# A change to a kernel

A Trainium2 kernel in raw Bass. Each change is traced through the code before it is run; then its result is given, and at the end why.

## The inputs

From the reference program:

~~~python
kernel_name = 'mk_flamingo_gated_d1_seqx_r4_a3a7af'
~~~

The reference program's inputs, by name, type and shape:

~~~text
x: float32 [16, 256, 256]
ctx_1024: float32 [16, 256, 256]
g_xattn: float32 [1]
g_ffn: float32 [1]
L0_xattn_wq: float32 [256, 256]
L0_xattn_wk: float32 [256, 256]
L0_xattn_wv: float32 [256, 256]
L0_ffn_Wg: float32 [8, 256]
L0_ffn_W1: float32 [8, 704, 256]
L0_ffn_W2: float32 [8, 704, 256]
L0_ffn_W3: float32 [8, 256, 704]
~~~

## The kernel

This version passes the check below. Parts that the changes do not touch are left out, as marked.

~~~python
from contextlib import ExitStack
import numpy as np
import concourse.bass as bass
from concourse import mybir
ALU = mybir.AluOpType
ACT = mybir.ActivationFunctionType
F32 = mybir.dt.float32
BF16 = mybir.dt.bfloat16
F16 = mybir.dt.float16
I32 = mybir.dt.int32
U32 = mybir.dt.uint32
AX_X = mybir.AxisListType.X
P = 128
EPS = 1e-5
TOP_K = 2
ONE = 1 << 23
XN_EXP = 11
def gated_cross_attention_and_experts(nc, x, ctxT, g_xattn, g_ffn, wqT, wkT, wv, WgT, W1T, W2T, W3T, out):
    B, S, D = x.shape
    E = WgT.shape[1]
    H = W3T.shape[0]
    T = B * S
    KD = D // P
    KT = S // P
    NT = T // P
    KF = H // P
    HL = H - KF * P
    KH = KF + 1
    KM = 2 * KF + 1
    HM = KF * P
    HB = H // 2
    HEAD = 31
    ROW = D + 16
    W_AT, ID_AT = D, D + E
    RING = 8
    REGION = T + P
    MOE_TILES = (TOP_K * T + E * (P - 1)) // P
    BANK = 512
    ARENA = 6656
    COUNTED = B - 6
    ROWS = 4
    EARLY = 16
    LATE = MOE_TILES - EARLY
    PEELED = 12
# ... lines 45 to 48 left out
    PARTS = [(0, 0), (1, 0), (0, 1)]
    CONSTS = 2
    UNROLL = 8
# ... lines 52 to 58 left out
    xs = nc.dram_tensor("rows_by_expert", (E * REGION, ROW), F32, kind="Internal").ap()
    with ExitStack() as ctx:
        def sb(name, shape, dt=F32):
            return ctx.enter_context(nc.sbuf_tensor(name, shape, dt))
        def sem(name):
            return ctx.enter_context(nc.semaphore(name))
        psum = ctx.enter_context(nc.psum_tensor("psum", [P, 8, BANK], F32))
        bank = [psum[:, i, :] for i in range(8)]
        arena = ctx.enter_context(nc.sbuf_tensor("arena", [P, ARENA], F32))
        def carve(at, shape, rows=P):
            n = int(np.prod(shape))
            assert at + n <= ARENA
            names = " ".join("abcd"[:len(shape)])
            flat = arena[0:rows, at:at + n]
            if len(shape) == 1:
                return flat
            return flat.rearrange(f"p ({names}) -> p {names}", **dict(zip("abcd", shape)))
        w1 = [sb(f"w1_{n}", [P, KD, E * H], F16) for n in ("hi", "lo")]
        w2 = [sb(f"w2_{n}", [P, KD, E * H], F16) for n in ("hi", "lo")]
        w3 = [sb(f"w3_{n}", [P, KH, E * D], F16) for n in ("hi", "lo")]
        wg = [sb(f"wg_{n}", [P, KD, E], F16) for n in ("hi", "lo")]
        w12_in = sb("w12_in", [P, 2, KD, H])
        w3_in = sb("w3_in", [P, KH, D])
        ssq = sb("ssq", [P, 2])
        rt_ssq = sb("rt_ssq", [P, 1])
        rt_scale = sb("rt_scale", [P, 1], I32)
        rt_unscale = sb("rt_unscale", [P, 1], I32)
        rt_half = sb("rt_half", [P, 1], I32)
        halves = sb("halves", [P, 3, E], I32)
        w_scale = sb("w_scale", [P, 2], I32)
        w_unscale = sb("w_unscale", [P, 3, E], I32)
        wq_t = carve(5120, [KD, D])
        wk_t = carve(5632, [KD, D])
        wv_s = sb("wv_s", [P, KD, D])
        wg_s = sb("wg_s", [P, KD, E])
        qk = sb("qk", [P, KD, D])
        ident = sb("ident", [P, P])
        ident16 = sb("ident16", [P, P], F16)
        ones_f = sb("ones_f", [P, P])
        before = sb("before", [P, P], BF16)
        ones = sb("ones", [P, P], BF16)
# ... lines 100 to 106 left out
        gates = sb("gates", [P, 2])
        tanh_g = sb("tanh_g", [P, 2])
        silu_first = sb("silu_first", [P, 2])
        xa = sb("xa", [P, RING * KT, D])
        xn2r = sb("xn2r", [P, ROWS, KT, ROW])
        xn2f = carve(0, [KT, D])
# ... lines 113 to 115 left out
        mv2 = sb("mv2", [P, 2, KT, 2])
        var_eps = sb("var_eps", [P, 2, 2 * KT])
        rstd = sb("rstd", [P, 2, 2 * KT])
        shift = sb("shift", [P, 2, KT])
        wq_mean = sb("wq_mean", [P, KD])
        x_t = carve(3072, [KD, S])
        z_s = carve(3584, [KD, S])
# ... lines 123 to 126 left out
        sums = sb("sums", [P, 2, KT])
        rsum = sb("rsum", [P, KT])
        probs_t = carve(5632, [KT, S])
        xn2_t = carve(6144, [512]).bitcast(F16).rearrange("p (h c s) -> p h c s", h=2, c=KD)
        top8 = sb("top8", [P, KT, 8])
        idx8 = sb("idx8", [P, KT, 8], U32)
        hot = sb("hot", [P, KT, TOP_K, E])
        mask = sb("mask", [P, KT, E], BF16)
# ... lines 135 to 174 left out
        s_w = sem("s_w")
        s_gate = sem("s_gate")
        s_tanh = sem("s_tanh")
# ... lines 178 to 186 left out
        s_hi3 = sem("s_hi3")
        s_lo12 = sem("s_lo12")
        s_lo3 = sem("s_lo3")
        s_wg = sem("s_wg")
        s_rt_sq = sem("s_rt_sq")
        s_rt_ssq = sem("s_rt_ssq")
        s_rt_half = sem("s_rt_half")
        s_rt_scale = sem("s_rt_scale")
        s_pool = sem("s_pool")
        s_x2st = [sem(f"s_x2st{k}") for k in range(2)]
        s_xf = sem("s_xf")
        s_xh = sem("s_xh")
        s_shift = sem("s_shift")
        s_dummy = sem("s_dummy")
        s_x = [sem(f"s_x_{k}") for k in range(RING)]
        s_ctx = [sem(f"s_ctx{k}") for k in range(2)]
# ... lines 203 to 207 left out
        s_rstd = sem("s_rstd")
        s_xn2 = sem("s_xn2")
# ... lines 210 to 223 left out
        s_x2 = sem("s_x2")
        s_t2 = sem("s_t2")
        s_t2_copied = sem("s_t2_copied")
        s_rt = sem("s_rt")
        s_rcopy = sem("s_rcopy")
# ... lines 229 to 262 left out
        sc_ps = bank[3].rearrange("p (t s) -> p t s", t=KT)
        pt_ps = bank[4].rearrange("p (t s) -> p t s", t=KT)
        o_ps = bank[5].rearrange("p (t d) -> p t d", t=KT)
        t2_ps = bank[6].bitcast(F16).rearrange("p (h c s) -> p h c s", h=2, c=KD)
        rt_ps = bank[7][:, 0:KT * E]
        rank_ps = bank[7][:, 64:64 + KT * E]
        cnt_ps = bank[7][:, 128:128 + E]
        ssq_ps = bank[7][:, 192:194]
        rt_ssq_ps = bank[6][:, 0:1]
        g_ps = psum[:, 0:2, 0:HB]
        u_ps = psum[:, 2:4, 0:HB]
        y_ps = [bank[4 + k][:, 0:D] for k in range(2)]
        def at_least(eng, s, v):
            if not (isinstance(v, int) and v <= 0):
                eng.wait_ge(s, v)
# ... lines 278 to 284 left out
        def x_at(m):
            return KT * (m % RING)
        def live(m):
            return 0 <= m < B
# ... lines 289 to 370 left out
            def moe_step(i, j, k4, u, on):
                k = k4 % 2
                if on(i + 2):
                    wait_alone(sp, s_u, i + 1)
                    at = sp.value_load(row_i[0:1, bass.ds(i + 2, 1)], min_val=0, max_val=E * REGION - P)
                    rows = xs[bass.ds(at, P), 0:D].bitcast(F16)
                    sp.dma_start_transpose(xg_t[:, k].rearrange("p h c s -> p (h c) s"), rows).then_inc(s_xgt[k], 16)
                    wait_alone(sp, s_id, i + 1)
                    sp.dma_start(meta[:, k, :], xs[bass.ds(at, P), D:ROW]).then_inc(s_row[k], 16)
                if on(i):
                    wait_alone(sp, s_lo, i + 1)
                    wait_alone(sp, s_y, i - 1)
                    sp.dma_start_transpose(hid_t[k], hid_p[k]).then_inc(s_ht[k], 16)
                if isinstance(i, int) and PEELED - E // 2 <= i < PEELED:
                    for half in range(2):
                        pad(2 * (i - (PEELED - E // 2)) + half)
# ... lines 387 to 390 left out
        def _(pool):
# ... lines 392 to 406 left out
            pool.memset(done[:], 0.0)
            pool.memset(xn2r[:], 0.0)
            pool.wait_ge(s_pool, 5)
            pool.tensor_copy(ident16[:], ident[:])
            pool.iota(token[:], [[P, NT]], base=0, channel_multiplier=1)
            pool.iota(iota_e[:], [[1, E]], base=0, channel_multiplier=0, allow_small_or_imprecise_dtypes=True)
            pool.iota(region_of[:], [[REGION, E]], base=0, channel_multiplier=0, allow_small_or_imprecise_dtypes=True)
            pool.iota(iota_i[:], [[1, MOE_TILES]], base=0, channel_multiplier=0,
                      allow_small_or_imprecise_dtypes=True).then_inc(s_const, CONSTS)
            def deviations(n):
                k = n % 2
# ... lines 418 to 420 left out
                if live(n + 1):
                    pool.wait_ge(s_mv1, n + 2)
                at_least(pool, s_exp, min(n, B))
                if live(n - 2):
                    ins = pool.tensor_scalar(var_eps[:, k, 0:KT], mv2[:, k, :, 1], EPS, 2.0 ** (-2 * XN_EXP), ALU.add, ALU.mult)
                if live(n + 1):
                    ins = pool.tensor_scalar(var_eps[:, k, KT:2 * KT], mv1[:, 1 - k, :, 1], EPS, None, ALU.add)
                ins.then_inc(s_ve, 1)
                pool.wait_ge(s_ve, n + 2)
                pool.tensor_tensor(rstd[:, k, a:b], var_eps[:, k, a:b], neg_half[:, a:b], ALU.pow).then_inc(s_rstd, 1)
            def scatter(m):
                k = m % 2
                pool.wait_ge(s_slot, m + 1)
                for t in range(KT):
                    for c in range(TOP_K):
                        col = t * TOP_K + c
                        pool.indirect_dma_start(
                            out=xs[:, :], out_offset=bass.IndirectOffsetOnAxis(ap=slot_i[:, k, col:col + 1], axis=0),
                            in_=xn2r[:, m % ROWS, t, :], in_offset=None).then_inc(s_scat[k], 16)
            def low_rows(m):
                r = m % ROWS
                pool.wait_ge(s_xf, m + 1)
                pool.wait_ge(s_xh, m + 1)
                pool.tensor_tensor(xn2r[:, r, :, D // 2:D].bitcast(F16), xn2f,
                                   xn2r[:, r, :, 0:D // 2].bitcast(F16), ALU.subtract).then_inc(s_xn2, 1)
            for n in range(-1, B + 2):
                deviations(n)
                if live(n - 5):
                    scatter(n - 5)
                if live(n - 2):
                    low_rows(n - 2)
            scatter(B - 3)
            for k in range(2):
                pool.wait_ge(s_x2st[k], 16 * (B // 2))
            pool.wait_ge(s_dummy, 16)
# ... lines 456 to 476 left out
        def _(act):
            act.wait_ge(s_qk, 1)
            act.activation(qk[:], z_ps, ACT.Copy).then_inc(s_qk_copied, 1)
            def router_weights(n):
                if isinstance(n, int) and n == 0:
                    act.wait_ge(s_gate, 32)
                    act.activation(tanh_g[:], gates[:], ACT.Tanh).then_inc(s_tanh, 1)
                    act.wait_ge(s_w, 32)
                    act.activation(wg[0][:].bitcast(BF16), wg_s[:], ACT.Square, accum_out=rt_ssq[:]).then_inc(s_rt_sq, 1)
                    act.wait_ge(s_tanh, 1)
                if isinstance(n, int) and n == 1:
                    act.wait_ge(s_rt_scale, 1)
                    act.activation(wg[0][:], wg_s[:], ACT.Copy, scale=rt_scale[:].bitcast(F32)).then_inc(s_wg, 1)
            def copy_probs(m):
                act.wait_ge(s_pt, m + 1)
                act.activation(probs_t, pt_ps, ACT.Copy).then_inc(s_pt_copied, 1)
            def norm_rows(m):
                act.wait_ge(s_shift, m + 1)
                at_least(act, s_xn2, m)
                for t in range(KT):
                    ins = act.activation(xn2f[:, t, :], xa[:, x_at(m) + t, :], ACT.Identity,
                                         scale=rstd[:, m % 2, t:t + 1], bias=shift[:, m % 2, t:t + 1])
                ins.then_inc(s_xf, 1)
            def copy_rows(m):
                act.wait_ge(s_t2, m + 1)
                act.activation(xn2_t, t2_ps, ACT.Copy).then_inc(s_t2_copied, 1)
            def store_rows(m):
                act.wait_ge(s_x2, m + 1)
                at_least(act, s_x2st[m % 2], 16 * (m // 2))
                act.dma_start(out_v[m], xa[:, x_at(m):x_at(m) + KT, :]).then_inc(s_x2st[m % 2], 16)
            def exponents(m):
                k = m % 2
# ... lines 509 to 523 left out
                ins.then_inc(s_sq, 1)
            for n in range(-1, B):
                k, e = n % 2, n // 2
                router_weights(n)
                if live(n):
                    act.wait_ge(s_z, n + 1)
                    act.activation(z_s, z_ps, ACT.Copy).then_inc(s_z_copied, 1)
                    act.wait_ge(s_v, n + 1)
                    act.activation(v_s[:, k], v_ps, ACT.Copy, scale=tanh_g[:, 0:1]).then_inc(s_v_copied, 1)
                if live(n - 3):
                    copy_rows(n - 3)
                if live(n - 1):
                    copy_probs(n - 1)
                if live(n - 2):
                    norm_rows(n - 2)
                    store_rows(n - 2)
                if live(n):
                    act.wait_ge(s_scale, n + 1)
                    act.activation((w1, w2)[k][0][:, :, e * H:(e + 1) * H], w12_in[:, k], ACT.Copy,
                                   scale=w_scale[:, 0:1].bitcast(F32)).then_inc(s_hi12, 1)
                    exponents(n)
                if n == B - 1:
# ... lines 546 to 556 left out
            def gate(i, u):
                act.wait_ge(s_g, i + 1)
                at_least(act, s_hmul, i)
                act.activation(act_g, g_ps, ACT.Silu, scale=w_unscale[:, 0, bass.ds(expert[u], 1)].bitcast(F32)).then_inc(s_silu, 1)
            def high(i, j, k):
                act.wait_ge(s_hmul, i + 1)
                if not (isinstance(i, int) and i < 2):
                    act.wait_ge(s_ht[k], 16 * j)
                act.activation(hid_p[k][:, 0:H], hid.rearrange("p b h -> p (b h)"), ACT.Copy).then_inc(s_hi, 1)
            def moe_step(i, j, k4, u, on):
                k = k4 % 2
                at = i if isinstance(i, int) else None
                if at == 3:
                    copy_rows(B - 1)
                if on(i):
                    gate(i, u)
                    if at == 0:
                        copy_probs(B - 1)
                        copy_rows(B - 3)
                    if at == 1:
                        copy_rows(B - 2)
                    high(i, j, k)
                    if at == 0 or at == 1:
                        norm_rows(B - 2 + i)
                        store_rows(B - 2 + i)
                if on(i - 2):
                    act.wait_ge(s_y, i - 1)
                    act.wait_ge(s_wsum, i - 1)
                    if not (isinstance(i, int) and i < 4):
                        act.wait_ge(s_add[k], 16 * (j - 1))
                    w4 = (k4 + 2) % 4
                    act.activation(y_s[:, k, :], y_ps[k], ACT.Copy, scale=wsum[:, w4:w4 + 1]).then_inc(s_y_copied, 1)
            act.wait_ge(s_unit, 1)
            act.wait_ge(s_map, 1)
            over_moe_tiles(act, moe_step, lambda i, n: take_experts(act, held, expert, i, n), lambda: act.wait_ge(s_map, 2))
        @block.tensor
        def _(pe):
# ... lines 594 to 601 left out
            def turn(dst, src, rows, cols, ident=ident):
                for c in range(cols):
                    for t in range(rows):
                        ins = pe.transpose(dst[:, c, t * P:(t + 1) * P], src[:, t, c * P:(c + 1) * P], ident[:])
                return ins
            def product(dst, left, right):
                for t in range(2):
                    for c in range(2):
                        ins = pe.matmul(dst[:, t, :], left[:, c, t * P:(t + 1) * P], right[:, c, :],
                                        start=(c == 0), stop=(c == 1))
                return ins
            def turn_probs(m):
                pe.wait_ge(s_exp, m + 1)
                at_least(pe, s_pt_copied, m)
                turn(pt_ps, probs, KT, KT).then_inc(s_pt, 1)
            def rank(m):
                pe.wait_ge(s_rcopy, m + 1)
                pe.wait_ge(s_seen1, m + 1)
                pe.matmul(rank_ps, before[:], mask[:].rearrange("p t e -> p (t e)"), start=True, stop=False)
                pe.matmul(rank_ps, ones[:], seen[:, m % 2].rearrange("p t e -> p (t e)"),
                          start=False, stop=True).then_inc(s_rank, 1)
            def values(m):
                pe.wait_ge(s_pt_copied, m + 1)
                pe.wait_ge(s_v_copied, m + 1)
                at_least(pe, s_x2, m)
                product(o_ps, probs_t, v_s[:, m % 2]).then_inc(s_pv, 1)
            def turn_rows(m):
                pe.wait_ge(s_xn2, m + 1)
                at_least(pe, s_t2_copied, m)
                for h in range(2):
                    ins = turn(t2_ps[:, h], xn2r[:, m % ROWS, :, h * D // 2:(h + 1) * D // 2].bitcast(F16), KT, KD, ident16)
                ins.then_inc(s_t2, 1)
            def router(m):
                pe.wait_ge(s_t2_copied, m + 1)
                at_least(pe, s_rcopy, m)
                at_least(pe, s_place, m - 1)
                pe.wait_ge(s_wg, 2)
                for t in range(KT):
                    for q, (a, b) in enumerate(PARTS):
                        for c in range(KD):
                            ins = pe.matmul(rt_ps[:, t * E:(t + 1) * E], xn2_t[:, a, c, t * P:(t + 1) * P], wg[b][:, c, :],
                                            start=(q == 0 and c == 0), stop=(q == 2 and c == KD - 1))
                ins.then_inc(s_rt, 1)
            def count(m):
                pe.wait_ge(s_seen, m)
                pe.matmul(cnt_ps, ones[:], seen[:, m % 2, 0, :], start=True, stop=True).then_inc(s_cnt, 1)
            def weight_sum(u):
                pe.wait_ge(s_sq, u + 1)
                at_least(pe, s_half, u)
                w = 1 + u % 2
                pe.matmul(ssq_ps[:, 0:w], ones_f[:], ssq[:, 0:w], start=True, stop=True).then_inc(s_ssq, 1)
            for n in range(-1, B):
                k = n % 2
                if live(n):
# ... lines 656 to 661 left out
                    if n == 0:
                        pe.wait_ge(s_w, 32)
                    product(v_ps, ctx_s[:, k], wv_s).then_inc(s_v, 1)
                if n == 0:
                    pe.wait_ge(s_rt_sq, 1)
                    pe.matmul(rt_ssq_ps, ones_f[:], rt_ssq[:], start=True, stop=True).then_inc(s_rt_ssq, 1)
                if live(n - 3):
                    turn_rows(n - 3)
                if live(n - 1):
                    turn_probs(n - 1)
                if live(n):
                    pe.wait_ge(s_z_copied, n + 1)
                    pe.wait_ge(s_t1_copied, n + 1)
                    product(sc_ps, x_t, z_s).then_inc(s_sc, 1)
                if live(n - 3):
                    router(n - 3)
                if n == COUNTED + 4:
                    count(COUNTED)
                if live(n - 4):
                    rank(n - 4)
                if live(n):
                    weight_sum(n)
                if live(n - 1):
                    values(n - 1)
                if live(n + 1):
                    m = n + 1
                    pe.wait_ge(s_x[m % RING], 16 * (m // RING) + 16)
                    at_least(pe, s_t1_copied, m)
                    turn(t1_ps, xa[:, x_at(m):x_at(m) + KT, :], KT, KD).then_inc(s_t1, 1)
            pe.wait_ge(s_lo12, 2 * E)
            pe.wait_ge(s_map, 1)
            def to_hidden(ps, w, e, k):
                for b in range(2):
                    for q, (x_part, w_part) in enumerate(PARTS):
                        for c in range(KD):
                            ins = pe.matmul(ps[:, b, :], xg_t[:, k, x_part, c, :], w[w_part][:, c, bass.ds(e * H + b * HB, HB)],
                                            start=(q == 0 and c == 0), stop=(q == 2 and c == KD - 1))
                return ins
# ... lines 700 to 709 left out
            def moe_step(i, j, k4, u, on):
                k = k4 % 2
                at = i if isinstance(i, int) else None
                if on(i):
                    pe.wait_ge(s_xgt[k], 16 * j + 16)
                    at_least(pe, s_silu, i)
                    if at == 0:
                        pe.wait_ge(s_t1_copied, B)
                    to_hidden(g_ps, w1, expert[u], k).then_inc(s_g, 1)
                    if at == 0:
                        turn_probs(B - 1)
                        turn_rows(B - 3)
                        pe.wait_ge(s_v_copied, B)
                    if at == 2 or at == 3:
                        router(B - 4 + i)
                        rank(B - 5 + i)
                    if at == 4:
                        rank(B - 1)
                        count(B)
                    at_least(pe, s_hmul, i)
                    to_hidden(u_ps, w2, expert[u], k).then_inc(s_u, 1)
                    if at == 0:
                        router(B - 3)
                        rank(B - 4)
                        values(B - 1)
                    if at == 1:
                        turn_rows(B - 2)
                if on(i - 2):
                    if at == 2:
                        pe.wait_ge(s_lo3, E)
                    pe.wait_ge(s_ht[k], 16 * j)
                    at_least(pe, s_y_copied, i - 3)
                    if at == 3:
                        pe.wait_ge(s_x2, B)
                    parts = [(c, 0, c) for c in range(KH)] + [(c, 1, c) for c in range(KH)] + [(KH + c, 0, c) for c in range(KF)]
                    for q, (c, w_part, r) in enumerate(parts):
                        ins = pe.matmul(y_ps[k], hid_t[k][:, c, :], w3[w_part][:, r, bass.ds(expert[u - 2] * D, D)],
                                        start=(q == 0), stop=(q == len(parts) - 1))
                    ins.then_inc(s_y, 1)
                    if at == 2:
                        turn_rows(B - 1)
            over_moe_tiles(pe, moe_step, take, lambda: pe.wait_ge(s_map, 2))
        @block.vector
        def _(dve):
            dve.wait_ge(s_const, CONSTS)
            def scales(half_exp, ssq_at, scale_at, s_h, s_s, n):
                dve.tensor_scalar(half_exp, ssq_at.bitcast(I32), 24, None, ALU.logical_shift_right).then_inc(s_h, 1)
                dve.wait_ge(s_h, n + 1)
                dve.tensor_scalar(scale_at, half_exp, -float(ONE), 203.0 * ONE, ALU.mult, ALU.add).then_inc(s_s, 1)
            def unscale(dst, half_exp, less):
                return dve.tensor_scalar(dst, half_exp, float(ONE), float((51 - less) * ONE), ALU.mult, ALU.add)
            def router_weights(n):
                if isinstance(n, int) and n == 0:
                    dve.wait_ge(s_rt_ssq, 1)
                    scales(rt_half[:], rt_ssq_ps, rt_scale[:], s_rt_half, s_rt_scale, 0)
                    unscale(rt_unscale[:], rt_half[:], XN_EXP)
                if isinstance(n, int) and n == 1:
                    dve.wait_ge(s_rt_scale, 1)
                    dve.wait_ge(s_wg, 1)
                    dve.scalar_tensor_tensor(out=wg[1][:], in0=wg_s[:], scalar=rt_scale[:].bitcast(F32), in1=wg[0][:],
                                             op0=ALU.mult, op1=ALU.subtract).then_inc(s_wg, 1)
            def lo12(u):
                e, k = u // 2, u % 2
                w = (w1, w2)[k]
                dve.wait_ge(s_hi12, u + 1)
                for c in range(KD):
                    ins = dve.scalar_tensor_tensor(out=w[1][:, c, e * H:(e + 1) * H], in0=w12_in[:, k, c],
                                                   scalar=w_scale[:, 0:1].bitcast(F32), in1=w[0][:, c, e * H:(e + 1) * H],
                                                   op0=ALU.mult, op1=ALU.subtract)
                ins.then_inc(s_lo12, 1)
            def lo3(e):
                dve.wait_ge(s_hi3, e + 1)
                dve.scalar_tensor_tensor(out=w3[1][:, :, e * D:(e + 1) * D], in0=w3_in[:], scalar=w_scale[:, 1:2].bitcast(F32),
                                         in1=w3[0][:, :, e * D:(e + 1) * D], op0=ALU.mult, op1=ALU.subtract).then_inc(s_lo3, 1)
# ... lines 784 to 804 left out
            def high_rows(m):
                k = m % 2
                dve.wait_ge(s_rstd, m + 4)
                dve.scalar_tensor_tensor(out=shift[:, k, :], in0=mv2[:, k, :, 0], scalar=-1.0, in1=rstd[:, k, 0:KT],
                                         op0=ALU.mult, op1=ALU.mult).then_inc(s_shift, 1)
                if m >= ROWS:
                    dve.wait_ge(s_scat[k], 16 * KT * TOP_K * (m // 2 - 1))
                for t in range(KT):
                    ins = dve.tensor_scalar(xn2r[:, m % ROWS, t, 0:D // 2].bitcast(F16), xa[:, x_at(m) + t, :], mv2[:, k, t, 0:1],
                                            rstd[:, k, t:t + 1], ALU.subtract, ALU.mult)
                ins.then_inc(s_xh, 1)
            def slots(m):
                k = m % 2
                dve.wait_ge(s_rank, m + 1)
                dve.tensor_tensor(place[:], rank_ps.rearrange("p (t e) -> p t e", t=KT),
                                  region_of[:].unsqueeze(1).to_broadcast([P, KT, E]), ALU.add).then_inc(s_place, 1)
                dve.wait_ge(s_place, m + 1)
                for c in range(TOP_K):
                    ins = dve.tensor_tensor(placed[:, :, c, :], hot[:, :, c, :], place[:], ALU.mult)
                ins.then_inc(s_placed, 1)
                dve.wait_ge(s_placed, m + 1)
                at_least(dve, s_scat[k], 16 * KT * TOP_K * (m // 2))
                with nc.allow_low_precision(reason="whole numbers below 2 ** 24"):
                    dve.tensor_reduce(slot_i[:, k, :], placed[:].rearrange("p t c e -> p (t c) e"), AX_X,
                                      ALU.add).then_inc(s_slot, 1)
# ... lines 830 to 854 left out
            def choose(m):
# ... lines 856 to 870 left out
                at_least(dve, s_rank, m)
                dve.tensor_tensor(mask[:], hot[:, :, 0, :], hot[:, :, 1, :], ALU.add).then_inc(s_mask, 1)
                dve.wait_ge(s_mask, m + 1)
                at_least(dve, s_seen, m)
                dve.tensor_tensor(seen[:, k, 1, :], seen[:, k, 0, :], mask[:, 0, :], ALU.add).then_inc(s_seen1, 1)
                dve.scalar_tensor_tensor(out=xn2r[:, m % ROWS, :, W_AT:W_AT + E], in0=rt_ps.rearrange("p (t e) -> p t e", t=KT),
                                         scalar=rt_unscale[:].bitcast(F32), in1=mask[:], op0=ALU.mult, op1=ALU.mult).then_inc(s_rcopy, 1)
                dve.wait_ge(s_seen1, m + 1)
                dve.tensor_tensor(seen[:, 1 - k, 0, :], seen[:, k, 1, :], mask[:, 1, :], ALU.add).then_inc(s_seen, 1)
            def units():
                dve.wait_ge(s_half, B)
                dve.wait_ge(s_tanh, 1)
                unscale(w_unscale[:, 0:2, :], halves[:, 0:2, :], XN_EXP)
                unscale(w_unscale[:, 2, :], halves[:, 2, :], 0)
                dve.tensor_scalar(h_unit[:, 0, :], halves[:, 0, :], -float(ONE), float((203 - HEAD) * ONE), ALU.mult, ALU.add)
                link(dve.tensor_scalar(h_unit[:, 1, :], halves[:, 0, :], float(ONE), float((51 + HEAD) * ONE), ALU.mult, ALU.add))
                link(dve.tensor_tensor(unscale_y[:], w_unscale[:, 1, :].bitcast(F32), w_unscale[:, 2, :].bitcast(F32), ALU.mult))
                dve.scalar_tensor_tensor(out=unscale_y[:], in0=unscale_y[:], scalar=tanh_g[:, 1:2], in1=h_unit[:, 1, :].bitcast(F32),
                                         op0=ALU.mult, op1=ALU.mult).then_inc(s_unit, 1)
            plan = [0]
            def link(ins):
                plan[0] += 1
                ins.then_inc(s_plan, 1)
                dve.wait_ge(s_plan, plan[0])
# ... lines 895 to 928 left out
            def other_tiles():
# ... lines 930 to 933 left out
                link(dve.scalar_tensor_tensor(out=tile_row[1], in0=tile_row[1], scalar=done[:, 0:1], in1=iota_i[0:1, 0:LATE],
                                              op0=ALU.add, op1=ALU.add))
                dve.tensor_scalar(row_i[:, EARLY:MOE_TILES], tile_row[1], float(P), pad_f[:, E - 1:E], ALU.mult, ALU.min).then_inc(s_map, 1)
            centre()
            for n in range(-2, B):
                k, e = n % 2, n // 2
                router_weights(n)
                if live(n - 4):
                    choose(n - 4)
                if live(n + 2):
                    first_moments(n + 2)
                if live(n - 2):
                    high_rows(n - 2)
                if live(n):
                    dve.wait_ge(s_ssq, n + 1)
                if n == COUNTED + 4:
                    dve.wait_ge(s_cnt, 1)
                    dve.tensor_scalar(cnt_i[:], cnt_ps[0:1], 0.0, None, ALU.add).then_inc(s_plan, 1)
                if live(n - 4):
                    slots(n - 4)
                if live(n):
                    half_exp = halves[:, k:1 + 2 * k, e]
                    scales(half_exp, ssq_ps[:, 0:1 + k], w_scale[:, 0:1 + k], s_half, s_scale, n)
                    maxima(n)
                if n == COUNTED + 4:
                    full_tiles()
                if n == B - 1:
                    lo12(n)
# ... lines 962 to 966 left out
                        lo3(e)
            units()
            lo3(E - 1)
            choose(B - 4)
            held = [dve.alloc_register(f"expert_{u}") for u in range(UNROLL)]
            expert = {}
            def combined(i, j, k, k4, e):
                dve.wait_ge(s_silu, i + 1)
                dve.wait_ge(s_u, i + 1)
                at_least(dve, s_hi, i)
                at_least(dve, s_lo, i)
                dve.scalar_tensor_tensor(out=hid, in0=u_ps, scalar=h_unit[:, 0, bass.ds(e, 1)].bitcast(F32), in1=act_g,
                                         op0=ALU.mult, op1=ALU.mult).then_inc(s_hmul, 1)
                dve.wait_ge(s_row[k], 16 * j + 16)
                at_least(dve, s_y_copied, i - 3)
                dve.tensor_tensor(wsum[:, k4:k4 + 1], meta[:, k, bass.ds(e, 1)], unscale_y[:, bass.ds(e, 1)], ALU.mult).then_inc(s_wsum, 1)
                if not (isinstance(i, int) and i < 4):
                    dve.wait_ge(s_add[k], 16 * (j - 1))
                dve.tensor_copy(id_s[:, k4:k4 + 1], meta[:, k, E:E + 1].bitcast(I32)).then_inc(s_id, 1)
            def low(i, k):
                dve.wait_ge(s_hi, i + 1)
                flat = hid.rearrange("p b h -> p (b h)")
                dve.tensor_tensor(hid_p[k][:, H:H + HL], flat[:, HM:H], hid_p[k][:, HM:H], ALU.subtract)
                dve.tensor_tensor(hid_p[k][:, H + HL:2 * H], flat[:, 0:HM], hid_p[k][:, 0:HM], ALU.subtract).then_inc(s_lo, 1)
            def moe_step(i, j, k4, u, on):
                k = k4 % 2
                at = i if isinstance(i, int) else None
                if at == 1 or at == 2:
                    choose(B - 4 + i)
                if at == 3:
                    slots(B - 2)
                    choose(B - 1)
                if at == 4:
                    dve.wait_ge(s_cnt, 2)
                    slots(B - 1)
                if on(i):
                    combined(i, j, k, k4, expert[u])
                    if at == 0:
                        high_rows(B - 2)
                        slots(B - 4)
                        residual(B - 1)
                    if at == 1:
                        high_rows(B - 1)
                    low(i, k)
                    if at == 1:
                        slots(B - 3)
                if at == 5:
                    pads()
                if at == 6:
                    other_tiles()
# ... lines 1017 to 1019 left out
def kernel(x, ctx_1024, g_xattn, g_ffn, L0_xattn_wq, L0_xattn_wk, L0_xattn_wv, L0_ffn_Wg, L0_ffn_W1, L0_ffn_W2, L0_ffn_W3):
# ... lines 1021 to 1038 left out
    for name, a in laid.items():
        a = np.ascontiguousarray(a)
        arrays[f"in_{name}"] = a
        args.append(nc.dram_tensor(f"in_{name}", a.shape, mybir.dt.from_np(a.dtype), kind="ExternalInput").ap())
    args.append(nc.dram_tensor("out_0", (x.shape[0] * x.shape[1] + P, x.shape[2]), F32, kind="ExternalOutput").ap())
# ... lines 1044 to 1047 left out
~~~

## The check

Each version is built for the chip and then run in the instruction-level simulator with its race detector on. The run must end, and the outputs must be finite and agree with the reference within bounds. A version can fail by a data race, a semaphore race, a deadlock, NaN or inf, wrong values, a read of memory that it has not written, or a refusal by the build. The simulator fills memory that was never written with NaN and refuses most reads of bytes that still belong to an earlier tile.

## Change 1, to the kernel above

~~~diff
--- before.py
+++ after.py
@@ -37,7 +37,7 @@
     MOE_TILES = (TOP_K * T + E * (P - 1)) // P
     BANK = 512
     ARENA = 6656
-    COUNTED = B - 6
+    COUNTED = B - 5
     ROWS = 4
     EARLY = 16
     LATE = MOE_TILES - EARLY
@@ -76,14 +76,9 @@
         w1 = [sb(f"w1_{n}", [P, KD, E * H], F16) for n in ("hi", "lo")]
         w2 = [sb(f"w2_{n}", [P, KD, E * H], F16) for n in ("hi", "lo")]
         w3 = [sb(f"w3_{n}", [P, KH, E * D], F16) for n in ("hi", "lo")]
-        wg = [sb(f"wg_{n}", [P, KD, E], F16) for n in ("hi", "lo")]
         w12_in = sb("w12_in", [P, 2, KD, H])
         w3_in = sb("w3_in", [P, KH, D])
         ssq = sb("ssq", [P, 2])
-        rt_ssq = sb("rt_ssq", [P, 1])
-        rt_scale = sb("rt_scale", [P, 1], I32)
-        rt_unscale = sb("rt_unscale", [P, 1], I32)
-        rt_half = sb("rt_half", [P, 1], I32)
         halves = sb("halves", [P, 3, E], I32)
         w_scale = sb("w_scale", [P, 2], I32)
         w_unscale = sb("w_unscale", [P, 3, E], I32)
@@ -91,9 +86,9 @@
         wk_t = carve(5632, [KD, D])
         wv_s = sb("wv_s", [P, KD, D])
         wg_s = sb("wg_s", [P, KD, E])
+        wg_c = sb("wg_c", [P, KD, E])
         qk = sb("qk", [P, KD, D])
         ident = sb("ident", [P, P])
-        ident16 = sb("ident16", [P, P], F16)
         ones_f = sb("ones_f", [P, P])
         before = sb("before", [P, P], BF16)
         ones = sb("ones", [P, P], BF16)
@@ -116,7 +111,6 @@
         mv2 = sb("mv2", [P, 2, KT, 2])
         var_eps = sb("var_eps", [P, 2, 2 * KT])
         rstd = sb("rstd", [P, 2, 2 * KT])
-        shift = sb("shift", [P, 2, KT])
         wq_mean = sb("wq_mean", [P, KD])
         x_t = carve(3072, [KD, S])
         z_s = carve(3584, [KD, S])
@@ -127,7 +121,7 @@
         sums = sb("sums", [P, 2, KT])
         rsum = sb("rsum", [P, KT])
         probs_t = carve(5632, [KT, S])
-        xn2_t = carve(6144, [512]).bitcast(F16).rearrange("p (h c s) -> p h c s", h=2, c=KD)
+        x2_t = carve(6144, [KD, S])
         top8 = sb("top8", [P, KT, 8])
         idx8 = sb("idx8", [P, KT, 8], U32)
         hot = sb("hot", [P, KT, TOP_K, E])
@@ -187,16 +181,12 @@
         s_hi3 = sem("s_hi3")
         s_lo12 = sem("s_lo12")
         s_lo3 = sem("s_lo3")
+        s_wg_sum = sem("s_wg_sum")
         s_wg = sem("s_wg")
-        s_rt_sq = sem("s_rt_sq")
-        s_rt_ssq = sem("s_rt_ssq")
-        s_rt_half = sem("s_rt_half")
-        s_rt_scale = sem("s_rt_scale")
         s_pool = sem("s_pool")
         s_x2st = [sem(f"s_x2st{k}") for k in range(2)]
         s_xf = sem("s_xf")
         s_xh = sem("s_xh")
-        s_shift = sem("s_shift")
         s_dummy = sem("s_dummy")
         s_x = [sem(f"s_x_{k}") for k in range(RING)]
         s_ctx = [sem(f"s_ctx{k}") for k in range(2)]
@@ -263,12 +253,12 @@
         sc_ps = bank[3].rearrange("p (t s) -> p t s", t=KT)
         pt_ps = bank[4].rearrange("p (t s) -> p t s", t=KT)
         o_ps = bank[5].rearrange("p (t d) -> p t d", t=KT)
-        t2_ps = bank[6].bitcast(F16).rearrange("p (h c s) -> p h c s", h=2, c=KD)
+        t2_ps = bank[6].rearrange("p (c s) -> p c s", c=KD)
         rt_ps = bank[7][:, 0:KT * E]
         rank_ps = bank[7][:, 64:64 + KT * E]
         cnt_ps = bank[7][:, 128:128 + E]
         ssq_ps = bank[7][:, 192:194]
-        rt_ssq_ps = bank[6][:, 0:1]
+        wg_sum_ps = bank[6][:, 0:E]
         g_ps = psum[:, 0:2, 0:HB]
         u_ps = psum[:, 2:4, 0:HB]
         y_ps = [bank[4 + k][:, 0:D] for k in range(2)]
@@ -407,7 +397,6 @@
             pool.memset(done[:], 0.0)
             pool.memset(xn2r[:], 0.0)
             pool.wait_ge(s_pool, 5)
-            pool.tensor_copy(ident16[:], ident[:])
             pool.iota(token[:], [[P, NT]], base=0, channel_multiplier=1)
             pool.iota(iota_e[:], [[1, E]], base=0, channel_multiplier=0, allow_small_or_imprecise_dtypes=True)
             pool.iota(region_of[:], [[REGION, E]], base=0, channel_multiplier=0, allow_small_or_imprecise_dtypes=True)
@@ -422,6 +411,8 @@
                     pool.wait_ge(s_mv1, n + 2)
                 at_least(pool, s_exp, min(n, B))
                 if live(n - 2):
+                    at_least(pool, s_rcopy, n - 3)
+                if live(n - 2):
                     ins = pool.tensor_scalar(var_eps[:, k, 0:KT], mv2[:, k, :, 1], EPS, 2.0 ** (-2 * XN_EXP), ALU.add, ALU.mult)
                 if live(n + 1):
                     ins = pool.tensor_scalar(var_eps[:, k, KT:2 * KT], mv1[:, 1 - k, :, 1], EPS, None, ALU.add)
@@ -437,6 +428,12 @@
                         pool.indirect_dma_start(
                             out=xs[:, :], out_offset=bass.IndirectOffsetOnAxis(ap=slot_i[:, k, col:col + 1], axis=0),
                             in_=xn2r[:, m % ROWS, t, :], in_offset=None).then_inc(s_scat[k], 16)
+            def norm_rows(m):
+                at_least(pool, s_xn2, m)
+                for t in range(KT):
+                    ins = pool.tensor_scalar(xn2f[:, t, :], xa[:, x_at(m) + t, :], mv2[:, m % 2, t, 0:1],
+                                             rstd[:, m % 2, t:t + 1], ALU.subtract, ALU.mult)
+                ins.then_inc(s_xf, 1)
             def low_rows(m):
                 r = m % ROWS
                 pool.wait_ge(s_xf, m + 1)
@@ -445,11 +442,13 @@
                                    xn2r[:, r, :, 0:D // 2].bitcast(F16), ALU.subtract).then_inc(s_xn2, 1)
             for n in range(-1, B + 2):
                 deviations(n)
-                if live(n - 5):
-                    scatter(n - 5)
+                if live(n - 2):
+                    pool.wait_ge(s_rstd, n + 2)
+                    norm_rows(n - 2)
+                if live(n - 4):
+                    scatter(n - 4)
                 if live(n - 2):
                     low_rows(n - 2)
-            scatter(B - 3)
             for k in range(2):
                 pool.wait_ge(s_x2st[k], 16 * (B // 2))
             pool.wait_ge(s_dummy, 16)
@@ -477,29 +476,16 @@
         def _(act):
             act.wait_ge(s_qk, 1)
             act.activation(qk[:], z_ps, ACT.Copy).then_inc(s_qk_copied, 1)
-            def router_weights(n):
-                if isinstance(n, int) and n == 0:
-                    act.wait_ge(s_gate, 32)
-                    act.activation(tanh_g[:], gates[:], ACT.Tanh).then_inc(s_tanh, 1)
-                    act.wait_ge(s_w, 32)
-                    act.activation(wg[0][:].bitcast(BF16), wg_s[:], ACT.Square, accum_out=rt_ssq[:]).then_inc(s_rt_sq, 1)
-                    act.wait_ge(s_tanh, 1)
-                if isinstance(n, int) and n == 1:
-                    act.wait_ge(s_rt_scale, 1)
-                    act.activation(wg[0][:], wg_s[:], ACT.Copy, scale=rt_scale[:].bitcast(F32)).then_inc(s_wg, 1)
+            def gates_of_branches():
+                act.wait_ge(s_gate, 32)
+                act.activation(tanh_g[:], gates[:], ACT.Tanh).then_inc(s_tanh, 1)
+                act.wait_ge(s_tanh, 1)
             def copy_probs(m):
                 act.wait_ge(s_pt, m + 1)
                 act.activation(probs_t, pt_ps, ACT.Copy).then_inc(s_pt_copied, 1)
-            def norm_rows(m):
-                act.wait_ge(s_shift, m + 1)
-                at_least(act, s_xn2, m)
-                for t in range(KT):
-                    ins = act.activation(xn2f[:, t, :], xa[:, x_at(m) + t, :], ACT.Identity,
-                                         scale=rstd[:, m % 2, t:t + 1], bias=shift[:, m % 2, t:t + 1])
-                ins.then_inc(s_xf, 1)
             def copy_rows(m):
                 act.wait_ge(s_t2, m + 1)
-                act.activation(xn2_t, t2_ps, ACT.Copy).then_inc(s_t2_copied, 1)
+                act.activation(x2_t, t2_ps, ACT.Copy).then_inc(s_t2_copied, 1)
             def store_rows(m):
                 act.wait_ge(s_x2, m + 1)
                 at_least(act, s_x2st[m % 2], 16 * (m // 2))
@@ -524,18 +510,18 @@
                 ins.then_inc(s_sq, 1)
             for n in range(-1, B):
                 k, e = n % 2, n // 2
-                router_weights(n)
+                if n == 0:
+                    gates_of_branches()
                 if live(n):
                     act.wait_ge(s_z, n + 1)
                     act.activation(z_s, z_ps, ACT.Copy).then_inc(s_z_copied, 1)
                     act.wait_ge(s_v, n + 1)
                     act.activation(v_s[:, k], v_ps, ACT.Copy, scale=tanh_g[:, 0:1]).then_inc(s_v_copied, 1)
-                if live(n - 3):
-                    copy_rows(n - 3)
+                if live(n - 2):
+                    copy_rows(n - 2)
                 if live(n - 1):
                     copy_probs(n - 1)
                 if live(n - 2):
-                    norm_rows(n - 2)
                     store_rows(n - 2)
                 if live(n):
                     act.wait_ge(s_scale, n + 1)
@@ -566,18 +552,15 @@
             def moe_step(i, j, k4, u, on):
                 k = k4 % 2
                 at = i if isinstance(i, int) else None
-                if at == 3:
+                if at == 2:
                     copy_rows(B - 1)
                 if on(i):
                     gate(i, u)
                     if at == 0:
                         copy_probs(B - 1)
-                        copy_rows(B - 3)
-                    if at == 1:
                         copy_rows(B - 2)
                     high(i, j, k)
                     if at == 0 or at == 1:
-                        norm_rows(B - 2 + i)
                         store_rows(B - 2 + i)
                 if on(i - 2):
                     act.wait_ge(s_y, i - 1)
@@ -626,21 +609,18 @@
                 at_least(pe, s_x2, m)
                 product(o_ps, probs_t, v_s[:, m % 2]).then_inc(s_pv, 1)
             def turn_rows(m):
-                pe.wait_ge(s_xn2, m + 1)
+                pe.wait_ge(s_x2, m + 1)
                 at_least(pe, s_t2_copied, m)
-                for h in range(2):
-                    ins = turn(t2_ps[:, h], xn2r[:, m % ROWS, :, h * D // 2:(h + 1) * D // 2].bitcast(F16), KT, KD, ident16)
-                ins.then_inc(s_t2, 1)
+                turn(t2_ps, xa[:, x_at(m):x_at(m) + KT, :], KT, KD).then_inc(s_t2, 1)
             def router(m):
                 pe.wait_ge(s_t2_copied, m + 1)
                 at_least(pe, s_rcopy, m)
                 at_least(pe, s_place, m - 1)
-                pe.wait_ge(s_wg, 2)
-                for t in range(KT):
-                    for q, (a, b) in enumerate(PARTS):
-                        for c in range(KD):
-                            ins = pe.matmul(rt_ps[:, t * E:(t + 1) * E], xn2_t[:, a, c, t * P:(t + 1) * P], wg[b][:, c, :],
-                                            start=(q == 0 and c == 0), stop=(q == 2 and c == KD - 1))
+                pe.wait_ge(s_wg, 1)
+                for t in range(KT):
+                    for c in range(KD):
+                        ins = pe.matmul(rt_ps[:, t * E:(t + 1) * E], x2_t[:, c, t * P:(t + 1) * P], wg_c[:, c, :],
+                                        start=(c == 0), stop=(c == KD - 1))
                 ins.then_inc(s_rt, 1)
             def count(m):
                 pe.wait_ge(s_seen, m)
@@ -663,22 +643,23 @@
                         pe.wait_ge(s_w, 32)
                     product(v_ps, ctx_s[:, k], wv_s).then_inc(s_v, 1)
                 if n == 0:
-                    pe.wait_ge(s_rt_sq, 1)
-                    pe.matmul(rt_ssq_ps, ones_f[:], rt_ssq[:], start=True, stop=True).then_inc(s_rt_ssq, 1)
-                if live(n - 3):
-                    turn_rows(n - 3)
+                    for c in range(KD):
+                        ins = pe.matmul(wg_sum_ps, ones_f[:], wg_s[:, c, :], start=(c == 0), stop=(c == KD - 1))
+                    ins.then_inc(s_wg_sum, 1)
+                if live(n - 2):
+                    turn_rows(n - 2)
                 if live(n - 1):
                     turn_probs(n - 1)
                 if live(n):
                     pe.wait_ge(s_z_copied, n + 1)
                     pe.wait_ge(s_t1_copied, n + 1)
                     product(sc_ps, x_t, z_s).then_inc(s_sc, 1)
+                if live(n - 2):
+                    router(n - 2)
+                if n == COUNTED + 3:
+                    count(COUNTED)
                 if live(n - 3):
-                    router(n - 3)
-                if n == COUNTED + 4:
-                    count(COUNTED)
-                if live(n - 4):
-                    rank(n - 4)
+                    rank(n - 3)
                 if live(n):
                     weight_sum(n)
                 if live(n - 1):
@@ -718,22 +699,22 @@
                     to_hidden(g_ps, w1, expert[u], k).then_inc(s_g, 1)
                     if at == 0:
                         turn_probs(B - 1)
-                        turn_rows(B - 3)
+                        turn_rows(B - 2)
                         pe.wait_ge(s_v_copied, B)
-                    if at == 2 or at == 3:
-                        router(B - 4 + i)
-                        rank(B - 5 + i)
+                    if at == 2:
+                        router(B - 1)
+                        rank(B - 2)
                     if at == 4:
                         rank(B - 1)
                         count(B)
                     at_least(pe, s_hmul, i)
                     to_hidden(u_ps, w2, expert[u], k).then_inc(s_u, 1)
                     if at == 0:
-                        router(B - 3)
-                        rank(B - 4)
+                        router(B - 2)
+                        rank(B - 3)
                         values(B - 1)
                     if at == 1:
-                        turn_rows(B - 2)
+                        turn_rows(B - 1)
                 if on(i - 2):
                     if at == 2:
                         pe.wait_ge(s_lo3, E)
@@ -746,8 +727,6 @@
                         ins = pe.matmul(y_ps[k], hid_t[k][:, c, :], w3[w_part][:, r, bass.ds(expert[u - 2] * D, D)],
                                         start=(q == 0), stop=(q == len(parts) - 1))
                     ins.then_inc(s_y, 1)
-                    if at == 2:
-                        turn_rows(B - 1)
             over_moe_tiles(pe, moe_step, take, lambda: pe.wait_ge(s_map, 2))
         @block.vector
         def _(dve):
@@ -758,16 +737,12 @@
                 dve.tensor_scalar(scale_at, half_exp, -float(ONE), 203.0 * ONE, ALU.mult, ALU.add).then_inc(s_s, 1)
             def unscale(dst, half_exp, less):
                 return dve.tensor_scalar(dst, half_exp, float(ONE), float((51 - less) * ONE), ALU.mult, ALU.add)
-            def router_weights(n):
-                if isinstance(n, int) and n == 0:
-                    dve.wait_ge(s_rt_ssq, 1)
-                    scales(rt_half[:], rt_ssq_ps, rt_scale[:], s_rt_half, s_rt_scale, 0)
-                    unscale(rt_unscale[:], rt_half[:], XN_EXP)
-                if isinstance(n, int) and n == 1:
-                    dve.wait_ge(s_rt_scale, 1)
-                    dve.wait_ge(s_wg, 1)
-                    dve.scalar_tensor_tensor(out=wg[1][:], in0=wg_s[:], scalar=rt_scale[:].bitcast(F32), in1=wg[0][:],
-                                             op0=ALU.mult, op1=ALU.subtract).then_inc(s_wg, 1)
+            def centre_router():
+                dve.wait_ge(s_wg_sum, 1)
+                for c in range(KD):
+                    ins = dve.scalar_tensor_tensor(out=wg_c[:, c, :], in0=wg_sum_ps, scalar=-1.0 / D, in1=wg_s[:, c, :],
+                                                   op0=ALU.mult, op1=ALU.add)
+                ins.then_inc(s_wg, 1)
             def lo12(u):
                 e, k = u // 2, u % 2
                 w = (w1, w2)[k]
@@ -805,8 +780,6 @@
             def high_rows(m):
                 k = m % 2
                 dve.wait_ge(s_rstd, m + 4)
-                dve.scalar_tensor_tensor(out=shift[:, k, :], in0=mv2[:, k, :, 0], scalar=-1.0, in1=rstd[:, k, 0:KT],
-                                         op0=ALU.mult, op1=ALU.mult).then_inc(s_shift, 1)
                 if m >= ROWS:
                     dve.wait_ge(s_scat[k], 16 * KT * TOP_K * (m // 2 - 1))
                 for t in range(KT):
@@ -873,15 +846,18 @@
                 dve.wait_ge(s_mask, m + 1)
                 at_least(dve, s_seen, m)
                 dve.tensor_tensor(seen[:, k, 1, :], seen[:, k, 0, :], mask[:, 0, :], ALU.add).then_inc(s_seen1, 1)
-                dve.scalar_tensor_tensor(out=xn2r[:, m % ROWS, :, W_AT:W_AT + E], in0=rt_ps.rearrange("p (t e) -> p t e", t=KT),
-                                         scalar=rt_unscale[:].bitcast(F32), in1=mask[:], op0=ALU.mult, op1=ALU.mult).then_inc(s_rcopy, 1)
+                dve.wait_ge(s_rstd, m + 4)
+                for t in range(KT):
+                    ins = dve.scalar_tensor_tensor(out=xn2r[:, m % ROWS, t, W_AT:W_AT + E], in0=rt_ps[:, t * E:(t + 1) * E],
+                                                   scalar=rstd[:, k, t:t + 1], in1=mask[:, t, :], op0=ALU.mult, op1=ALU.mult)
+                ins.then_inc(s_rcopy, 1)
                 dve.wait_ge(s_seen1, m + 1)
                 dve.tensor_tensor(seen[:, 1 - k, 0, :], seen[:, k, 1, :], mask[:, 1, :], ALU.add).then_inc(s_seen, 1)
             def units():
                 dve.wait_ge(s_half, B)
                 dve.wait_ge(s_tanh, 1)
                 unscale(w_unscale[:, 0:2, :], halves[:, 0:2, :], XN_EXP)
-                unscale(w_unscale[:, 2, :], halves[:, 2, :], 0)
+                unscale(w_unscale[:, 2, :], halves[:, 2, :], XN_EXP)
                 dve.tensor_scalar(h_unit[:, 0, :], halves[:, 0, :], -float(ONE), float((203 - HEAD) * ONE), ALU.mult, ALU.add)
                 link(dve.tensor_scalar(h_unit[:, 1, :], halves[:, 0, :], float(ONE), float((51 + HEAD) * ONE), ALU.mult, ALU.add))
                 link(dve.tensor_tensor(unscale_y[:], w_unscale[:, 1, :].bitcast(F32), w_unscale[:, 2, :].bitcast(F32), ALU.mult))
@@ -937,25 +913,26 @@
             centre()
             for n in range(-2, B):
                 k, e = n % 2, n // 2
-                router_weights(n)
-                if live(n - 4):
-                    choose(n - 4)
+                if n == 0:
+                    centre_router()
+                if live(n - 3):
+                    choose(n - 3)
                 if live(n + 2):
                     first_moments(n + 2)
                 if live(n - 2):
                     high_rows(n - 2)
                 if live(n):
                     dve.wait_ge(s_ssq, n + 1)
-                if n == COUNTED + 4:
+                if n == COUNTED + 3:
                     dve.wait_ge(s_cnt, 1)
                     dve.tensor_scalar(cnt_i[:], cnt_ps[0:1], 0.0, None, ALU.add).then_inc(s_plan, 1)
-                if live(n - 4):
-                    slots(n - 4)
+                if live(n - 3):
+                    slots(n - 3)
                 if live(n):
                     half_exp = halves[:, k:1 + 2 * k, e]
                     scales(half_exp, ssq_ps[:, 0:1 + k], w_scale[:, 0:1 + k], s_half, s_scale, n)
                     maxima(n)
-                if n == COUNTED + 4:
+                if n == COUNTED + 3:
                     full_tiles()
                 if n == B - 1:
                     lo12(n)
@@ -967,7 +944,7 @@
                         lo3(e)
             units()
             lo3(E - 1)
-            choose(B - 4)
+            choose(B - 3)
             held = [dve.alloc_register(f"expert_{u}") for u in range(UNROLL)]
             expert = {}
             def combined(i, j, k, k4, e):
@@ -991,8 +968,8 @@
             def moe_step(i, j, k4, u, on):
                 k = k4 % 2
                 at = i if isinstance(i, int) else None
-                if at == 1 or at == 2:
-                    choose(B - 4 + i)
+                if at == 1:
+                    choose(B - 2)
                 if at == 3:
                     slots(B - 2)
                     choose(B - 1)
@@ -1003,13 +980,11 @@
                     combined(i, j, k, k4, expert[u])
                     if at == 0:
                         high_rows(B - 2)
-                        slots(B - 4)
+                        slots(B - 3)
                         residual(B - 1)
                     if at == 1:
                         high_rows(B - 1)
                     low(i, k)
-                    if at == 1:
-                        slots(B - 3)
                 if at == 5:
                     pads()
                 if at == 6:
~~~

### Trace

1. The diff, in order.
   - `COUNTED` goes from B-6 to B-5.
   - `wg_c` and `s_wg_sum` arrive.
   - `xn2_t` becomes fp32 `x2_t` at arena 6144; `t2_ps` becomes fp32 in bank 6; `wg_sum_ps` sits in bank 6.
   - Pool: `s_rcopy` wait in `deviations`; `norm_rows` moved here from ACT; `scatter` one trip earlier, trailing `scatter(B - 3)` gone.
   - ACT: only the tanh remains of `router_weights`; `copy_rows` one trip earlier.
   - PE: `turn_rows` transposes `xa`; one fp32 router product; `rank` and `count` earlier.
   - DVE: `centre_router`; `rstd` scales the routing weight; third `unscale` takes `XN_EXP`; `choose` and `slots` earlier.

2. Algebra. Does centring the weights replace normalising rows? `wg_sum_ps` is ones.T @ `wg_s` over both chunks, the column sum on every partition. `wg_c` = `wg_s` - sum/D, so x2 @ `wg_c` equals (x2 - mean) @ Wg. The missing factor is a positive `rstd` per row, which leaves the top two unchanged. `rstd` comes from (var+EPS)·2^-22 to the power -1/2, so it carries 2^11; the stored weight is 2^11 too large. `unscale(..., XN_EXP)` takes 2^11 from `w_unscale[:, 2]`, which enters `unscale_y` once. The scales cancel; the odd-looking constant is needed.

3. Operands. `t2_ps` is KD·S = 512 fp32, exactly a bank, and `x2_t` occupies the same 512 words as before. `centre_router` has one PSUM input and one SBUF input; the two `rcopy` instructions have one PSUM tensor, a `[P,1]` fp32 scalar and `mask`. The Trainium skill's PSUM page allows VectorE only one PSUM tensor input, which both respect. Pool's `norm_rows` touches SBUF only.

4. Start of `wg_c`. PE waits `s_w` 32 at n=0 before the sums; DVE waits `s_wg_sum` 1, hence `wg_s` has landed for it as well. PE's `router` waits `s_wg` 1, the single increment. Could `turn_rows(0)` overwrite bank 6 during the centring read? It waits `s_x2` 1, from the residual, later on DVE (its body is left out, the call for B-1 is on DVE). The matmul stands where the old sum stood, so DVE at n=0 waits on the same PE position.

5. `rstd` lifetime. `deviations(m+2)` writes slot m%2 and brings `s_rstd` to m+4; `choose(m)` waits exactly m+4. The next writer of the slot is `deviations(m+4)`, which waits `s_rcopy` n-3 = m+1, completion of `choose(m)`'s reads. For m=0: written at n=2, reused at n=4 after `s_rcopy` 1. Pool's own reader waits `s_rstd` n+2. No hazard remains on that slot.

6. The mean in `mv2` is now read by Pool. Could the residual of m+2 overwrite `mv2[m%2]` first? Pool runs `norm_rows(m)` and `low_rows(m)` (which waits `s_xf` m+1) before `deviations(m+3)`. `high_rows(m+1)` on DVE waits `s_rstd` m+5 from there. At the tail, `high_rows(B-2)` waits B+2 and precedes the printed `residual(B-1)`, so B-3's read is finished. In the loop the residual call is among left-out lines.

7. `xa` ring. PE's `turn_rows(m)` now reads the slot. `copy_rows(m)` waits `s_t2`, and precedes `store_rows(m)` on ACT, so a completed store implies that read ended. Pool's `norm_rows(m)` has no such tie to the store; `s_xn2` would cover it. The wait in `load_x` is left out, so this stays undecided.

8. `x2_t` and `xn2f`. `copy_rows(m+1)` waits `s_t2` m+2, issued on PE after `router(m)`; MATMULs complete in program order according to the Trainium skill's TensorE page, so the read of `x2_t` is over. `norm_rows(m)` waits `s_xn2` m before rewriting `xn2f`.

9. Bank 7. `router(m)` at PE n=m+2 waits `s_rcopy` m, from `choose(n-3)` at DVE n, past all of DVE's n-1 reads. First trip: at n=2 the wait is for 0, so could it collide with `scales(1)` reading `ssq_ps`? PE first runs `turn_probs(1)`, waiting `s_exp` 2; ACT reaches `exponents(1)` only after `s_scale` 2, which follows that read. Later DVE waits `s_ssq` n+1 before `cnt_ps` and `rank_ps`, so PE's bank 7 writes of trip n are done.

10. Count. At n=B-2 PE runs `count(B-5)` with `s_seen` B-5, given by `choose(B-6)` at DVE n=B-3. The slot `seen[(B-5)%2, 0]` is rewritten by `choose(B-4)`, which waits `s_rank` B-4, thus `rank(B-5)`, next after the count on PE. The consumers of `COUNTED` in the tile plan and SP waits are left out, and an odd count matters there only if they halve it carelessly.

11. Scatter. `scatter(m)` at n=m+4 waits `s_slot` m+1 from DVE n=m+3. Its low rows: `norm_rows(m+2)` just before waited `s_xn2` m+2, so they have landed. `high_rows(m)` waits for the scatter of m-4, issued at Pool n=m, two trips earlier. The loop's last trip n=B+1 issues B-3, replacing the removed line without a duplicate.

12. Tail.
   - Tile 0: PE does `turn_rows(B-2)`, `router(B-2)`, `rank(B-3)`, `values(B-1)`; ACT copies B-2; DVE does `high_rows(B-2)`, `slots(B-3)`, `residual(B-1)`.
   - Tile 1: `choose(B-2)` waits for `router(B-2)`; DVE passed `s_rank` B-2 already, so `rank(B-3)` cannot collide. `turn_rows(B-1)` waits `s_x2` B, incremented in tile 0.
   - Tile 2: ACT copies B-1 before its gate; `router(B-1)` waits `s_rcopy` B-1 and `s_place` B-2, both earlier. DVE waits `s_rank` B-1 in `slots(B-2)` at 3 before `choose(B-1)`.
   - Tile 4: `rank(B-1)` needs `s_rcopy` B, from tile 3. Pool's `deviations(B+1)` needs `s_rcopy` B-2, given before the tiles. No cycle appears.

13. Weighing. No printed line gives a fault. The riskiest new access is the read of `rstd` by `choose` against Pool's rewrite, closed by `at_least(pool, s_rcopy, n - 3)`. Residual doubt rests on the unseen ring wait for Pool's `xa` read and on unseen uses of `COUNTED`. The forecast is that the check will be passed, with a data race as the runner-up.

Verdict before the run: it passes the check (chance of passing: 77 in 100).

### Result

The version failed with a data race.

~~~text
RaceCondition: Single-core race (core 0)
READ(xn2r) without proper synchronization with prior op WRITE(xn2r) which is Pool instruction #177, but this READ is only synchronized with Pool instructions through #172. The current op is SDMA packets on SWDGE queue 0 (qPoolDynamic) engines 0,1,2,3,4,5,6,7,8,9,10,11,12,13,14,15 (#62 on engine 0).
Prior Instruction I-1377 :  PL TensorTensor wait:S[s_xh]>=16 out=[dt.float16@xn2r_set+3520:[[4352, 128], [544, 2], [1, 256]]] in=[dt.float32@arena_set:[[6656, 128], [1, 512]], dt.float16@xn2r_set+3264:[[4352, 128], [544, 2], [1, 256]]] op=AluOpType.subtract  update:S[s_xn2]++1
Current Instruction I-1406 :  PL DMACopy out=[dt.float32@rows_by_expert_set:[[272, 33792], [1, 272]]] in=[dt.float32@xn2r_set+1632:[[2176, 128], [1, 272]], dt.int32@slot_i_set+4:[[8, 128], [1, 1]], R[Pool_last_index_1404]] queue=qPoolDynamic mode=Copy oob_is_err=True cce_op=AluOpType.bypass single_packet=False ant_dge_precooked=False  update:S[s_scat1]+=16
  Fi
~~~

## Trying a fix

The prior write, Pool #177, waits s_xh 16, so it is low_rows(15). The read starts at xn2r+1632 = 3·544, row 3, with slot_i+4, k=1: it is the first DMA of scatter(15). 33792 = 8·(256·B+128) gives B=16, so this is scatter(B-1), likely called in the left-out tail. The message, cut at its end, has Pool synchronized only through #172. Counting back over the four DMAs of scatter(13), that is the last norm_rows(15) instruction, known by s_xf 16. Step 11's cover, norm_rows(m+2), does not exist for m=15. Formerly s_slot implied s_xn2 m+1 through turn_rows, router, choose, rank and slots; the change made turn_rows wait s_x2. scatter must wait for s_xn2 m+1 itself, which covers both loop and tail calls. Other printed readers of low rows: none.

~~~diff
--- before.py
+++ after.py
@@ -423,4 +423,5 @@
                 k = m % 2
                 pool.wait_ge(s_slot, m + 1)
+                pool.wait_ge(s_xn2, m + 1)
                 for t in range(KT):
                     for c in range(TOP_K):
~~~

The wait makes low_rows(m) complete before any of the four DMAs of scatter(m) is issued. Each low_rows(m) stands two trips or more earlier on Pool, and its own waits do not depend on scatter(m), so no deadlock arises. No tile, count or space changes. scatter(14) was covered by norm_rows(15), so 15 was the only bare case. The remaining risk is a second fault in the left-out tile lines that the first message hid. Chance of passing: 88 in 100.

The patched version passed the check.

The run confirms that the added wait removes the reported race; it was not run on a chip. The patch cures the fault and takes back nothing of the change. For `m` up to 14 the wait repeats an order already given. The forecast's "two trips or more earlier" is false for the tail: `low_rows(15)` stands in the loop's last trip, n = 17, and `low_rows(14)` one trip before. The tail call was guessed from left-out lines.

## Why change 1 failed

The rule that decides the case, which the Trainium skill's GPSIMD page states, is that completion gates whatever waits on the instruction's semaphore and does not hold back the next Pool instruction. Program order on Pool therefore did not protect the row. Before the change, `pe.wait_ge(s_xn2, m + 1)` in `turn_rows` did. A chip was not run; the long wait for `s_slot` makes stale halves there unlikely in practice.

The trace in hindsight. Step 11 made the slip. It reasoned that "`norm_rows(m+2)` just before waited `s_xn2` m+2, so they have landed", which holds for loop scatters, and ended at "The loop's last trip n=B+1 issues B-3". Rows B-2 and B-1 must be scattered too, since DVE runs `slots(B - 2)` and `slots(B - 1)`. Step 12 checked the tail of PE, ACT and DVE but not these scatters.

No step took up the wait on `s_xn2` removed from `turn_rows`; step 1 does not list it. Listing the remaining printed waits on `s_xn2` before the run would have shown a maximum of B-1 against B increments. Step 13's "No printed line gives a fault" is therefore false. Its runner-up, a data race, was the right class, but was tied to `xa` and `COUNTED`, and the message names neither. Step 7's claim that `copy_rows(m)` precedes `store_rows(m)` on ACT is false for m = B-1, which is stored in tile 1 and copied in tile 2; this is harmless, since no later row is loaded into that slot. The patched version passed, so the remaining doubts of steps 7 and 10 showed no fault in the check.

To carry over. When a change drops a wait from one engine's consumer, list who else was ordered through it, and check the remaining waits on that semaphore up to its last value, here for DMAs that Pool issues after its own compute writes.
